# A change to a kernel

A Trainium2 kernel in Tile. Each change is traced through the code before it is run; then its result is given, and at the end why.

## The inputs

The reference program's inputs, by name, type and shape:

~~~text
x: float32 [1, 128, 256]
ctx_768: float32 [1, 12544, 192]
L0_xattn_Wq: float32 [256, 256]
L0_xattn_bq: float32 [256]
L0_xattn_Wk: float32 [192, 256]
L0_xattn_bk: float32 [256]
L0_xattn_Wv: float32 [192, 256]
L0_xattn_bv: float32 [256]
L0_xattn_W1: float32 [256, 512]
L0_xattn_b1: float32 [512]
L0_xattn_W2: float32 [512, 256]
L0_xattn_b2: float32 [256]
L0_attn_c_attn_w: float32 [256, 768]
L0_attn_c_attn_b: float32 [768]
L0_attn_c_proj_w: float32 [256, 256]
L0_attn_c_proj_b: float32 [256]
L0_ffn_Wg: float32 [256, 8]
L0_ffn_bg: float32 [8]
L0_ffn_W1: float32 [8, 256, 1024]
L0_ffn_b1: float32 [8, 1024]
L0_ffn_W2: float32 [8, 1024, 256]
L0_ffn_b2: float32 [8, 256]
L1_xattn_Wq: float32 [256, 1024]
L1_xattn_Wk: float32 [192, 1024]
L1_xattn_Wv: float32 [192, 1024]
L1_xattn_Wo: float32 [1024, 256]
L1_xattn_bo: float32 [256]
L1_attn_W: float32 [256, 256]
L1_ffn_router_kernel_DE: float32 [256, 8]
L1_ffn_kernel_gating_EDF: float32 [8, 256, 512]
L1_ffn_kernel_up_EDF: float32 [8, 256, 512]
L1_ffn_kernel_down_EFD: float32 [8, 512, 256]
~~~

## The kernel

This version passes the check below. Parts that the changes do not touch are left out, as marked.

~~~python
from contextlib import ExitStack, contextmanager
import concourse.bass as bass
import concourse.tile as tile
from concourse import mybir
from concourse.masks import make_identity
from concourse._compat import with_exitstack
F32 = mybir.dt.float32
AF = mybir.ActivationFunctionType
ALU = mybir.AluOpType
AX = mybir.AxisListType
P = 128
D = 256
C = 192
SK = 12544
NH = 16
NE = 8
KB = 512
SB = 1024
# ... lines 19 to 25 left out
def perceiver(ctx: ExitStack, tc: tile.TileContext, a: dict, out: bass.AP):
    nc = tc.nc
    const = ctx.enter_context(tc.tile_pool(name="const", bufs=1))
    ring = ctx.enter_context(tc.tile_pool(name="ring", bufs=RING))
    xp = ctx.enter_context(tc.tile_pool(name="xp", bufs=2))
    small = ctx.enter_context(tc.tile_pool(name="small", bufs=4))
    banks = {}
    @contextmanager
    def psum_pool(name, w):
        with tc.tile_pool(name=name, bufs=2, space=bass.MemoryType.PSUM) as pool:
            banks["pool"], banks["w"] = pool, w
            yield pool
    def ps_s(name):
        return banks["pool"].tile([P, 2, KB], F32, tag="s", name=name)
    def ps_w(name):
        return banks["pool"].tile([P, KB], F32, tag="w", name=name, bufs=banks["w"])
    def slot(name):
# ... lines 43 to 48 left out
    ps_wide, ps_t, ps_mm = ps_s, ps_w, ps_w
# ... lines 50 to 54 left out
    def context_weight(pool, name, ap):
        n = ap.shape[1]
        lo = pool.tile([P, n], F32, tag=name + "_lo", name=name + "_lo")
        hi = pool.tile([P, n], F32, tag=name + "_hi", name=name + "_hi")
        nc.sync.dma_start(lo, ap[0:P, :])
        nc.sync.dma_start(hi[0:64, :], ap[P:C, :])
        nc.sync.dma_start(hi[64:P, :], ap[P:C, :])
        return lo, hi
    ident = const.tile([P, P], F32, name="ident")
    make_identity(nc, ident)
    ones = const.tile([P, P], F32, name="ones")
# ... lines 66 to 94 left out
    def add_row(ps, off, n, start=False, rows=rows):
# ... lines 96 to 99 left out
    def layernorm(x, name, bank=None):
        stats = small.tile([P, nc.vector.BN_STATS_DIM], F32, tag="bnst", name=name + "_st")
        nc.vector.bn_stats(stats, x)
        mv = small.tile([P, nc.vector.BN_AGGR_DIM], F32, tag="bnmv", name=name + "_mv")
        nc.vector.bn_aggr(mv, stats)
        std = small.tile([P, 1], F32, tag="std", name=name + "_std")
        nc.scalar.activation(std, mv[:, 1:2], AF.Sqrt, bias=eps)
        if bank is None:
            table(AF.Exp, name + "_table")
        rstd = small.tile([P, 1], F32, tag="rstd", name=name + "_rstd")
        nc.vector.reciprocal(rstd, std)
        xn = xp.tile([P, D], F32, tag="xn", name=name)
        nc.vector.tensor_scalar(xn, x, mv[:, 0:1], rstd, ALU.subtract, ALU.mult)
        return xn, transposed(xp, xn, 2, name + "T", tag="xnT", bank=bank)
    def transposed(pool, t, n, name, tag, bank=None, **kw):
        tT = pool.tile([P, n, P], F32, tag=tag, name=name, **kw)
        for g in range(0, n, 4):
            m = min(4, n - g)
            pt = ps_t(f"{name}_ps{g}") if bank is None else bank
            for i in range(m):
                nc.tensor.transpose(pt[:, i * P : (i + 1) * P], t[:, (g + i) * P : (g + i + 1) * P], ident)
            nc.vector.tensor_copy(tT[:, g : g + m, :].rearrange("p c n -> p (c n)"), pt[:, : m * P])
        return tT
    def residual(x, ps, name):
        y = xp.tile([P, D], F32, tag="x", name=name)
        nc.vector.tensor_tensor(y, ps, x, ALU.add)
        return y
    def normalised(pool, acc, hd, name):
        rden = small.tile([P, NH], F32, tag="rden", name=name + "_rden")
        nc.vector.reciprocal(rden, acc[:, :, hd])
        o = pool.tile([P, NH, hd], F32, tag="o", name=name)
        nc.vector.tensor_tensor(
            o, acc[:, :, 0:hd], rden.unsqueeze(2).to_broadcast([P, NH, hd]), ALU.mult
        )
        return o.rearrange("p h d -> p (h d)")
    NS = (SK + SB - 1) // SB
    def load_context(pool, name, s, bufs, queue=None, place=None):
        k0 = s * SB
        n = min(SB, SK - k0)
        h = n // 2
        if place is None:
            lo = pool.tile([P, SB], F32, tag="ctx_lo", name=name + "_lo", bufs=bufs)
            hi = pool.tile([P, SB // 2], F32, tag="ctx_hi", name=name + "_hi", bufs=bufs)
        else:
            lo, hi = place(name + "_lo"), place(name + "_hi")
        queue = queue or nc.sync
        queue.dma_start(lo[:, :n], a["ctxT"][0:P, k0 : k0 + n])
        for r in range(2):
            queue.dma_start(
# ... lines 149 to 166 stand in the diff
        def tiled():
            for kc in range(h // P):
                ks = slice(kc * P, (kc + 1) * P)
# ... lines 170 to 185 stand in the diff
            nc.tensor.transpose(pt[:, i * P : (i + 1) * P], src[:, i, :], ident)
        return pt[:, : m * P].rearrange("p (m q) -> p m q", q=P)
    def spread_column(dst, col):
        nc.tensor.transpose(dst, col.to_broadcast([P, P]), ident)
    def evacuated(i, dst, src):
        if i:
            nc.scalar.copy(dst, src)
        else:
            nc.vector.tensor_copy(dst, src)
    def router(logits, name, then=None):
        nmax = small.tile([P, 1], F32, tag="r_nmax", name=name + "_nmax")
        nc.vector.tensor_reduce(nmax, logits, AX.X, ALU.max, negate=True)
        pr = small.tile([P, NE], F32, tag="r_e", name=name + "_e")
        nc.scalar.activation(pr, logits, AF.Exp, bias=nmax)
        tot = small.tile([P, 1], F32, tag="r_tot", name=name + "_tot")
        nc.vector.tensor_reduce(tot, pr, AX.X, ALU.add)
        rtot = small.tile([P, 1], F32, tag="r_rtot", name=name + "_rtot")
        nc.vector.reciprocal(rtot, tot)
        if then is not None:
            table(then, name + "_table")
        prob = small.tile([P, NE], F32, tag="r_p", name=name + "_p")
        nc.vector.tensor_scalar(prob, pr, rtot, None, ALU.mult)
        best = []
        for i in range(2):
            m = small.tile([P, 1], F32, tag=f"r_m{i}", name=f"{name}_m{i}")
            nc.vector.tensor_reduce(m, prob, AX.X, ALU.max)
            at = small.tile([P, NE], F32, tag=f"r_at{i}", name=f"{name}_at{i}")
            nc.vector.scalar_tensor_tensor(at, prob, m, rank, ALU.is_equal, ALU.mult)
            first = small.tile([P, 1], F32, tag=f"r_first{i}", name=f"{name}_first{i}")
            nc.vector.tensor_reduce(first, at, AX.X, ALU.max)
            oh = small.tile([P, NE], F32, tag=f"r_oh{i}", name=f"{name}_oh{i}")
            nc.vector.tensor_scalar(oh, at, first, None, ALU.is_equal)
            best.append((m, oh))
            if i == 0:
                rest = small.tile([P, NE], F32, tag="r_rest", name=name + "_rest")
                nc.vector.scalar_tensor_tensor(rest, oh, -2.0, prob, ALU.mult, ALU.add)
                prob = rest
        return best
    def combined(best, ws, scale, name):
        w = small.tile([P, NE], F32, tag="r_w", name=name + "_w")
        nc.vector.tensor_scalar(w, best[0][1], ws[0], None, ALU.mult)
        w2 = small.tile([P, NE], F32, tag="r_w2", name=name + "_w2")
        nc.vector.scalar_tensor_tensor(w2, best[1][1], ws[1], w, ALU.mult, ALU.add)
        w3 = small.tile([P, NE], F32, tag="r_w3", name=name + "_w3")
        nc.vector.tensor_scalar(w3, w2, scale, None, ALU.mult)
        return w3
    with tc.tile_pool(name="l0w", bufs=1) as lw:
        x = xp.tile([P, D], F32, tag="x", name="x0")
        nc.sync.dma_start(x, a["x"][0])
        xwk = context_weight(lw, "xwk", a["L0_xattn_Wk"])
# ... lines 236 to 238 left out
        with tc.tile_pool(name="l0x", bufs=1) as work, ExitStack() as ps0:
            pp = ps0.enter_context(psum_pool("ps0", 2))
            AHEAD, LAG = 4, 13
            NV = 5
# ... lines 243 to 245 left out
            first = [t % per_octet % 10 == 0 for t in range(len(groups))]
# ... lines 247 to 253 left out
            kTs, ps, mx, spreads, kept, os, deferred = {}, {}, {}, {}, {}, {}, {}
            vs = [work.tile([P, 8, 152], F32, name=f"x0_v{i}") for i in range(NV)]
# ... lines 256 to 263 left out
            ctxs = {}
# ... lines 265 to 284 left out
            def pieces(t):
# ... lines 286 to 292 left out
                lo, hi, h = ctxs[m]
# ... lines 294 to 297 left out
                def keys_out(r, src):
                    dst = kTs[m][:, r * h : (r + 1) * h]
# ... lines 300 to 303 left out
                def values_out(r, src):
                    n = h // P
                    dst = v[:, r * n : (r + 1) * n, 0:136].rearrange("p k (h d) -> p k h d", d=17)[:, :, :, 0:16]
                    evacuated(filling, dst, src[:, :h].rearrange("p (k h d) -> p k h d", h=8, d=16))
                def first_half(kind, make, w, evacuate):
                    bank = spare if kind == "v" and m < 2 else None
                    unit = make(f"x0_{kind}{m}", w, ctxs[m], j, bank)
                    tiled, whole, out = work_of[kind]
# ... lines 312 to 328 left out
            def scores(t):
                m, g = groups[t]
                st = [ps_s(f"x0_s{t}_{k}") for k in range(2)]
                for c in range(2):
                    ks = slice((2 * g + c) * P, (2 * g + c + 1) * P)
                    for i in range(4):
                        rs = slice(32 * i, 32 * i + 32)
# ... lines 336 to 358 left out
            def fold(b):
                spreads[b] = work.tile([P, 4, 256], F32, tag="spread", name=f"x0_spread{b}", bufs=2)
                for k in (1, 0):
                    dst, m = spreads[b][:, 2 * k : 2 * k + 2], mx[b][:, k].rearrange("p a (c n) -> p a c n", c=2)
                    if last_of[b] - start_of[b] < 9:
                        nc.vector.tensor_reduce(dst, m.rearrange("p a c n -> p a n c"), AX.X, ALU.max)
                    else:
                        nc.vector.tensor_tensor(dst, m[:, :, 0], m[:, :, 1], ALU.max)
            def range_maximum(b):
                for k in (1, 0):
                    free = last_of[b] + 1 - LAG + 2 >= start_of[b] - 1
                    pt = bank_m(f"x0_mt{b}_1") if k and free else ps_w(f"x0_mt{b}_{k}")
# ... lines 371 to 395 left out
            def shift(engine, t, k, banks, by):
                if banks.stop > banks.start:
                    v = ps[t][k].rearrange("p (a c n) -> p a c n", a=2, c=2)[:, banks]
                    n = banks.stop - banks.start
                    engine.tensor_tensor(v, v, by[:, banks].unsqueeze(2).to_broadcast([P, n, 2, 256]), ALU.add)
# ... lines 401 to 406 left out
            def exponent(t, k):
                nc.scalar.activation(ps[t][k], ps[t][k], AF.Exp)
            def attend(t):
                m, g = groups[t]
                b = range_of[t]
                if first[t]:
                    os[b] = bank_o(f"x0_o{b}")
                p = ps.pop(t)
                v = vs[m % NV]
                for c in range(2):
                    for u in range(2):
                        for i in range(4):
                            n0 = KB * (i % 2) + 256 * c + P * u
                            nc.tensor.matmul(
                                os[b][32 * i : 32 * i + 32, u * P : (u + 1) * P],
                                v[:, 2 * g + c, 17 * (2 * i + u) : 17 * (2 * i + u) + 32],
                                p[i // 2][:, n0 : n0 + P],
                                start=(first[t] and c == 0 and u == 0), stop=(last[t] and c == 1),
                                skip_group_check=True,
                            )
# ... lines 427 to 430 left out
            def gather(b, oT):
                pt = turned(ps_w(f"x0_ot{b}"), oT)
# ... lines 433 to 452 left out
            with tc.manual_schedule():
                tiled, whole, k_out = pieces(0)
# ... lines 455 to 457 left out
                _, xnT = layernorm(x, "ln0", early[:, 0])
# ... lines 459 to 462 left out
                for t in range(len(groups) + LAG + 1):
# ... lines 464 to 485 left out
                    ahead = [f for n in behind(t) for f in pieces(n)]
# ... lines 487 to 512 left out
            with tc.manual_schedule():
# ... lines 514 to 522 left out
                def load_pair(n):
                    hi = slot(f"k0_hi{n}")
                    for s in range(n, min(n + 2, NS)):
                        k0, h = s * SB, min(SB, SK - s * SB) // 2
                        lo = slot(f"k0_lo{s}")
# ... lines 528 to 534 left out
                def first_keys():
                    for s in range(NS):
                        h = pairs[s][2]
                        pk, tiled, whole = project_keys(f"k0_{s}", kw, pairs[s], 0)
# ... lines 539 to 545 left out
                steps = first_keys()
# ... lines 547 to 592 left out
                _, xnT = layernorm(x, "ln1")
# ... lines 594 to 599 left out
        with tc.tile_pool(name="l0a", bufs=1) as work, tc.manual_schedule():
# ... lines 601 to 619 left out
            pv = ps_mm("a0_pv")
# ... lines 621 to 628 left out
            for g in range(2):
                for u in range(2):
                    for i in range(4):
                        rs = slice(32 * i, 32 * i + 32)
# ... lines 633 to 635 left out
            ps = []
# ... lines 637 to 679 left out
    lw = ctx.enter_context(tc.tile_pool(name="l1w", bufs=1))
    wg = weight(lw, "wg", a["L0_ffn_Wg"])
    awT = weight(lw, "awT", a["L1_attn_WT"])
# ... lines 683 to 685 left out
    with tc.tile_pool(name="l0f", bufs=2) as work, tc.manual_schedule():
        experts[2] = expert_weights(2)
        _, xnT = layernorm(x, "ln2")
# ... lines 689 to 702 left out
        def between(e, st):
            hb = work.tile([P, 8, P], F32, tag="hb", name=f"f0_hb{e}")
            b1 = cols[:, COL_B1 + 8 * e : COL_B1 + 8 * e + 8]
            nc.vector.tensor_tensor(hb, st, b1.unsqueeze(2).to_broadcast([P, 8, P]), ALU.add)
# ... lines 707 to 709 left out
        def down(e, hT):
            w2 = experts[e][1]
            py = ps_mm(f"f0_py{e}")
            for f in range(8):
                nc.tensor.matmul(py[:, :D], hT[:, f, :], w2[f // 4][:, f % 4, :], start=(f == 0), stop=(f == 7))
# ... lines 715 to 717 left out
        den = small.tile([P, 1], F32, tag="den", name="f0_den")
        nc.vector.tensor_scalar(den, best[0][0], best[1][0], 1e-6, ALU.add, ALU.add)
        rden = small.tile([P, 1], F32, tag="rden1", name="f0_rden")
# ... lines 721 to 723 left out
        for e in range(NE):
# ... lines 725 to 729 left out
            if e == 0:
                pt = ps_t("f0_weT_ps")
                nc.tensor.transpose(pt[0:NE, 0:P], we, ident)
                weT = lw.tile([NE, P], F32, name="f0_weT")
                nc.vector.tensor_copy(weT, pt[0:NE, 0:P])
            py = down(e, hT)
            if e == 0:
                pb = ps_mm("f0_pb")
                nc.tensor.matmul(pb[:, :D], weT, b2, start=True, stop=True)
                x = residual(x, pb[:, :D], "x3_b")
            if e + 3 < NE:
                experts[e + 3] = expert_weights(e + 3)
            elif e == NE - 1:
                load_pair(10)
                load_pair(12)
            y = xp.tile([P, D], F32, tag="x", name=f"x3_{e}")
            nc.vector.scalar_tensor_tensor(y, py[:, :D], we[:, e : e + 1], x, ALU.mult, ALU.add)
# ... lines 747 to 754 stand in the diff
        ctxs, kTs, vs, ps, mx, sums, spreads, os = {}, {}, {}, {}, {}, {}, {}, {}
        folded, negm, final, ywo = {}, {}, {}, []
        qT = work.tile([P, 8, P], F32, name="x1_qT")
        with tc.manual_schedule():
            ywq = [slot_weight(f"ywq{c}", a["L1_xattn_Wq"][c * P : (c + 1) * P]) for c in range(2)]
            fill(2)
            _, xnT = layernorm(x, "ln3")
            fill(1)
            def queries(j0, j1):
                pq = ps_mm(f"x1_pq{j0}")
                for j in range(j0, j1):
                    for c in range(2):
                        nc.tensor.matmul(
                            pq[:, (j - j0) * P : (j - j0 + 1) * P], ywq[c][:, 0, j * P : (j + 1) * P],
                            xnT[:, c, :], start=(c == 0), stop=(c == 1),
                        )
                nc.vector.tensor_scalar(
                    qT[:, j0:j1, :].rearrange("p j n -> p (j n)"), pq[:, : (j1 - j0) * P], 0.125, None, ALU.mult
                )
            queries(0, 1)
        oT = work.tile([P, 8, P], F32, name="x1_oT")
        def tiles_of(s):
# ... lines 777 to 808 stand in the diff
            for i, (c0, n) in enumerate(tiles_of(s)):
                st = ps_s(f"x1_s{t}_{i}")
                for c in range(n):
                    ks = slice((c0 + c) * P, (c0 + c + 1) * P)
                    for u in range(2):
                        rs = slice(64 * u, 64 * u + 64)
                        nc.tensor.matmul(
                            st[:, u, c * P : (c + 1) * P], kTs[t][rs, ks], qT[rs, j, :], start=True, stop=True
                        )
                sts.append(st[:, :, : n * P])
# ... lines 819 to 821 left out
        def keeping(t, sts):
            j, s = periods[t]
            ps[t] = [slot(f"x1_p{t}_{i}") for i in range(len(sts))]
            if s == 0:
                mx[j] = work.tile([P, 2, KB], F32, tag="mx", name=f"x1_mx{j}")
            def copy(i):
                nc.scalar.copy(scores_kept(ps[t][i], sts[i].shape[2] // P), sts[i])
            def maximum(i):
# ... lines 830 to 832 left out
                old = scores_kept(ps[t][0], 4) if s == 0 else mx[j][:, :, : n * P]
                nc.vector.tensor_tensor(mx[j][:, :, : n * P], sts[i], old, ALU.max)
            def first_maximum(i):
                if s or i:
                    n = sts[i].shape[2] // P
                    m = mx[j][:, :, : n * P]
                    old = scores_kept(ps[t][0], 4) if s == 0 else m
                    nc.vector.tensor_tensor(m, scores_kept(ps[t][i], n), old, ALU.max)
            return copy, maximum if j else first_maximum
        def keep(t, sts, between=None):
# ... lines 843 to 849 left out
            if between is not None:
# ... lines 851 to 855 left out
        def fold(j):
            folded[j] = work.tile([P, 2, P], F32, tag="folded", name=f"x1_folded{j}")
            nc.vector.tensor_reduce(folded[j], mx[j].rearrange("p a (c q) -> p a q c", q=P), AX.X, ALU.max)
        def pass_maximum(j):
            pt = turned(ps_w(f"x1_mt{j}"), folded[j])
            negm[j] = small.tile([P, 2], F32, tag="negm", name=f"x1_negm{j}")
            nc.vector.tensor_reduce(negm[j], pt, AX.X, ALU.max, negate=True)
        def pass_spread(j):
            spreads[j] = work.tile([P, 2, P], F32, tag="spread", name=f"x1_spread{j}", bufs=2)
            if j == PASSES - 1:
                final["sums"] = ps_s("x1_sums")
                final["both"] = ps_s("x1_both")
            pb = ps_w(f"x1_mb{j}")
            final["spread"] = pb
# ... lines 870 to 873 left out
        def once(*what):
            new = what not in done
            done.add(what)
            return new
        def shift(t, i, beside=False):
            j, s = periods[t]
            tiles = tiles_of(s)
            if i >= len(tiles) or not once("shift", t, i):
                return
            n = tiles[i][1]
            v = ps[t][i].rearrange("p (a c q) -> p a c q", a=2, q=P)[:, :, :n, :]
            engine, by = nc.gpsimd, spreads[j]
            if beside:
                engine, by = nc.vector, final["spread"][:, : 2 * P].rearrange("p (u q) -> p u q", q=P)
            engine.tensor_tensor(v, v, by.unsqueeze(2).to_broadcast([P, 2, n, P]), ALU.add)
        def shifted(t):
            j, s = periods[t]
            for i in range(2):
                shift(t, i, j == PASSES - 1 and (i == 0 or s == 0))
        def exponent(t, i):
            tiles = tiles_of(periods[t][1])
            if i < len(tiles) and once("exponent", t, i):
                v = scores_kept(ps[t][i], tiles[i][1])
                nc.scalar.activation(v, v, AF.Exp)
# ... lines 898 to 907 stand in the diff
                    for u in range(2):
                        us = slice(64 * u, 64 * u + 64)
                        n0 = KB * u + c * P
                        nc.tensor.matmul(
                            o[us, 0:P], vs[t][:, c0 + c, us], p[:, n0 : n0 + P],
                            start=(c0 + c == 0 and (s == 0 or not whole)),
                            stop=(c0 + c == total - 1 and (s == NS - 1 or not whole)), skip_group_check=True,
                        )
            return o
        def added(t, i):
# ... lines 918 to 921 left out
            p, n = ps[t][i], tiles[i][1]
            if j == PASSES - 1:
                total = final["sums"]
                if s == NS - 1:
# ... lines 926 to 929 left out
                if (s, i) == (NS - 2, len(tiles) - 1):
                    sums[j] = work.tile([P, 2, KB], F32, tag="wide", name="x1_allsums")
                nc.vector.tensor_tensor(sums.get(j, total), scores_kept(p, n), total, ALU.add)
                return
            v = p.rearrange("p (a c q) -> p a q c", a=2, q=P)[:, :, :, :n]
            part = work.tile([P, 2, P], F32, tag="part", name=f"x1_part{t}_{i}", bufs=3)
            nc.vector.tensor_reduce(part, v, AX.X, ALU.add)
# ... lines 937 to 939 left out
            total = work.tile([P, 2, P], F32, tag="sums", name=f"x1_sums{t}_{i}", bufs=3)
            nc.gpsimd.tensor_tensor(total, sums[j], part, ALU.add)
            sums[j] = total
        def attended(t, o):
# ... lines 944 to 946 left out
            if s == 0:
                os[j] = work.tile([P, P], F32, tag="o", name=f"x1_oacc{j}", bufs=2)
                nc.vector.tensor_copy(os[j], o[:, 0:P])
            else:
                nc.vector.tensor_tensor(os[j], o[:, 0:P], os[j], ALU.add)
        def pass_end(j):
            pd = ps_w(f"x1_den{j}")
            parts = [(sums[j], c) for c in range(sums[j].shape[2] // P)]
            if j == PASSES - 1:
                n = tiles_of(NS - 1)[0][1]
                parts += [(scores_kept(ps[NP - 1][0], n), c) for c in range(n)]
            for i, (part, c) in enumerate(parts):
                for u in range(2):
                    nc.tensor.matmul(
                        pd[64 * u : 64 * u + 64, 0:P], ones[:, 0:64], part[:, u, c * P : (c + 1) * P],
                        start=(i == 0), stop=(i == len(parts) - 1), skip_group_check=True,
                    )
            if j < PASSES - 1:
                nc.vector.reciprocal(pd[:, 0:P], pd[:, 0:P])
                nc.vector.tensor_tensor(oT[:, j, :], os[j], pd[:, 0:P], ALU.mult)
            else:
                os[j] = work.tile([P, P], F32, tag="o", name=f"x1_rden{j}", bufs=2)
                nc.vector.reciprocal(os[j], pd[:, 0:P])
        def projected(j0, j1):
            for j in range(j0, j1):
                nc.tensor.matmul(
                    final["both"][:, 1, :D], oT[:, j, :], ywo[j // 4][:, j % 4, :], start=(j == 0), stop=False
                )
        through = []
        queue = []
        def two_periods(t):
            at = periods[t][1]
            ends, ends_later, begins = at == NS - 1, at == NS - 2, at == 0
            b = [t - LAG, t + 1 - LAG]
            nx = [u + 2 for u in b]
            j = periods[t][0] - begins
            def taken(u, o):
                attended(u, o)
                if periods[u][1] == NS - 1:
                    through.append(periods[u][0])
            def summed(n, *new):
                queue.extend((u, i) for u in new for i in range(len(tiles_of(periods[u][1]))))
# ... lines 989 to 994 stand in the diff
            for u, o in os_:
# ... lines 996 to 1001 stand in the diff
                for u in nx[: 1 if ends_later else 2]:
                    shifted(u)
# ... lines 1004 to 1011 stand in the diff
                if begins:
                    maximum(1)
                    copy(1)
# ... lines 1015 to 1053 stand in the diff
                else:
                    maximum(0)
# ... lines 1056 to 1087 stand in the diff
            copy(0)
            if begins or ends:
                exponents(nx[1])
            if begins:
                summed(0, nx[1])
            if len(sts) == 2:
# ... lines 1094 to 1101 stand in the diff
        with tc.manual_schedule():
            for t in range(NP + LAG):
                if t in PAIRED:
                    if (t - PAIRED[0]) % 2 == 0:
                        two_periods(t)
                    continue
                before, live = t - LAG, t < NP
                e = before + 1
                end = live and periods[t][1] == NS - 1
                if before == NP - 1:
                    pass_end(PASSES - 1)
                o = attend(before) if 0 <= before else None
                if 0 < t <= NP and periods[t - 1][1] == NS - 1:
                    pass_spread(periods[t - 1][0])
                if t == NP + 1:
                    context(t)
                    ywo.extend(
# ... lines 1119 to 1128 stand in the diff
                k = keys(t + 1) if NS <= t + 1 < NP else None
                if t < NS:
# ... lines 1131 to 1140 stand in the diff
                    shifted(e + 1)
                late = 0 <= e < NP and periods[e][1] < 2
                if 0 <= e < NP and not late:
                    exponents(e)
                    if e == NP - 1:
                        table(AF.Sqrt, "ln4_table0")
                if o is not None:
                    added(before, 0)
                    if not end:
                        added(before, 1)
# ... lines 1151 to 1163 stand in the diff
                    fill(2 if t < 4 else 1)
                if t in (5, 7):
                    queries(*((1, 5) if t == 5 else (5, 8)))
                if end:
                    fold(periods[t][0])
# ... lines 1169 to 1185 stand in the diff
                    if end:
# ... lines 1187 to 1196 stand in the diff
            projected(PASSES - 1, PASSES)
# ... lines 1198 to 1204 stand in the diff
        for c in range(2):
            nc.tensor.matmul(ps[:, :P], xnT[:, c, :], xnT[:, c, :], start=(c == 0), stop=(c == 1))
        nmax = small.tile([P, 1], F32, tag="s_nmax", name="a1_nmax")
        nc.vector.tensor_reduce(nmax, ps[:, :P], AX.X, ALU.max, negate=True)
        nb = small.tile([P, 1], F32, tag="s_nb", name="a1_nb")
        nc.vector.tensor_scalar(nb, nmax, 1.0 / 16.0, None, ALU.mult)
        ex = work.tile([P, P], F32, name="a1_e")
        nc.scalar.activation(ex, ps[:, :P], AF.Exp, bias=nb, scale=1.0 / 16.0)
        table(AF.Sqrt, "ln5_table0")
        tot = small.tile([P, 1], F32, tag="s_tot", name="a1_tot")
        nc.vector.tensor_reduce(tot, ex, AX.X, ALU.add)
        rtot = small.tile([P, 1], F32, tag="s_rtot", name="a1_rtot")
# ... lines 1217 to 1245 stand in the diff
        for c in range(2):
            nc.tensor.matmul(pl[:, :NE], xnT[:, c, :], wr[:, c, :], start=(c == 0), stop=(c == 1))
        gu = [
            [slot_weight(f"f1_{k}{e}", a[f"L1_ffn_kernel_{k}_EDF"][e]) for k in ("gating", "up")]
            + [slot_weight(f"f1_wd{e}", a["L1_ffn_kernel_down_EFD"][e])]
            for e in range(NE)
        ]
        def up(e, st, i):
            for f in range(4):
                fs = slice(f * P, (f + 1) * P)
                for c in range(2):
# ... lines 1257 to 1263 left out
        def fused(e, st, act):
            fuse = work.tile([P, 4, P], F32, tag="fuse", name=f"f1_fuse{e}")
            nc.vector.tensor_tensor(fuse.rearrange("p f n -> p (f n)"), st[:, 1, :], act, ALU.mult)
# ... lines 1267 to 1271 left out
        dif = small.tile([P, 1], F32, tag="dif", name="f1_dif")
        nc.vector.tensor_tensor(dif, best[1][0], best[0][0], ALU.subtract)
        e2 = small.tile([P, 1], F32, tag="e2", name="f1_e2")
        nc.scalar.activation(e2, dif, AF.Exp)
        table(AF.Silu, "f1_table")
        den = small.tile([P, 1], F32, tag="den", name="f1_den")
        nc.vector.tensor_scalar(den, e2, 1.0, None, ALU.add)
        rden = small.tile([P, 1], F32, tag="rden1", name="f1_rden")
# ... lines 1280 to 1282 left out
        for e in range(NE):
# ... lines 1284 to 1288 left out
            py = ps_mm(f"f1_py{e}")
            for f in range(4):
                nc.tensor.matmul(py[:, :D], fuse[:, f, :], gu[e][2][:, f, :], start=(f == 0), stop=(f == 3))
            y = xp.tile([P, D], F32, tag="x", name=f"x6_{e}")
            nc.vector.scalar_tensor_tensor(y, py[:, :D], we[:, e : e + 1], x, ALU.mult, ALU.add)
# ... lines 1294 to 1338 left out
~~~

## The check

Each version is built for the chip and then run in the instruction-level simulator with its race detector on. The run must end, and the outputs must be finite and agree with the reference within bounds. A version can fail by a data race, a semaphore race, a deadlock, NaN or inf, wrong values, a read of memory that it has not written, or a refusal by the build. The simulator fills memory that was never written with NaN and refuses most reads of bytes that still belong to an earlier tile. Tile gives a tile its slot at its first write; tiles of one tag take their slots in the order in which the code first writes them, while other ready work may be reordered; a deadlock over slots is found when the kernel is built. The race detector takes semaphore waits and drains, with what follows from them, as order. Queue order serves between TensorE's matmuls and transposes, except in the row-tile case below; on another engine it does not order a compute instruction's write after an earlier compute instruction's read, whatever the distance. It also counts as data races, when nothing orders them, two engines on one PSUM bank and 32-partition quadrant, reads included; two matmuls from different row tiles of one tiling mode into one bank and quadrant; and two Pool instructions in which different Q7 cores both read or both write the same 16 partitions, the cores being counted from each operand's start partition. A wait on an engine's compute instruction covers its earlier compute instructions. Most reads of SBUF or PSUM bytes last written under another tensor's name are refused, padding included.

## Change 1, to the kernel above

~~~diff
--- before.py
+++ after.py
@@ -149,18 +149,18 @@
                 hi[64 * r : 64 * r + 64, :h], a["ctxT"][P:C, k0 + r * h : k0 + (r + 1) * h]
             )
         return lo, hi, h
-    def project_keys(name, wk, cx, j, bank=None, ahead=True):
+    def project_keys(name, wk, cx, j, bank=None):
         lo, hi, h = cx
         ps = [(bank or ps_w)(f"{name}_{r}") for r in range(2)]
         js = slice(j * P, (j + 1) * P)
         def tiled():
             for r in range(2):
                 rs = slice(64 * r, 64 * r + 64)
-                nc.tensor.matmul(ps[r][:, :h], wk[1][rs, js], hi[rs, :h], start=ahead, stop=not ahead)
+                nc.tensor.matmul(ps[r][:, :h], wk[1][rs, js], hi[rs, :h], start=True, stop=False)
         def whole(r):
-            nc.tensor.matmul(ps[r][:, :h], wk[0][:, js], lo[:, r * h : (r + 1) * h], start=not ahead, stop=ahead)
+            nc.tensor.matmul(ps[r][:, :h], wk[0][:, js], lo[:, r * h : (r + 1) * h], start=False, stop=True)
         return ps, tiled, whole
-    def project_values(name, wv, cx, j, bank=None, ahead=True):
+    def project_values(name, wv, cx, j, bank=None):
         lo, hi, h = cx
         ps = [(bank or ps_w)(f"{name}_{r}") for r in range(2)]
         js = slice(j * P, (j + 1) * P)
@@ -170,16 +170,46 @@
                 for r in range(2):
                     rs = slice(64 * r, 64 * r + 64)
                     nc.tensor.matmul(
-                        ps[r][:, ks], hi[rs, ks], wv[1][rs, js], start=(ahead and kc == 0), stop=not ahead,
+                        ps[r][:, ks], hi[rs, ks], wv[1][rs, js], start=(kc == 0), stop=False,
                         skip_group_check=True,
                     )
         def whole(r):
             for kc in range(h // P):
                 nc.tensor.matmul(
                     ps[r][:, kc * P : (kc + 1) * P], lo[:, r * h + kc * P : r * h + (kc + 1) * P],
-                    wv[0][:, js], start=(not ahead and kc == 0), stop=ahead, skip_group_check=True,
+                    wv[0][:, js], start=False, stop=True, skip_group_check=True,
                 )
         return ps, tiled, whole
+    def load_rows(t, ap):
+        nc.sync.dma_start(t, ap.rearrange("(c p) n -> p c n", p=64))
+    def load_context_rows(pool, name, s, bufs):
+        k0 = s * SB
+        h = min(SB, SK - k0) // 2
+        t = pool.tile([P, 3, KB], F32, tag="ctx", name=name, bufs=bufs)
+        for r in range(2):
+            load_rows(t[64 * r : 64 * r + 64, :, :h], a["ctxT"][:, k0 + r * h : k0 + (r + 1) * h])
+        return t, h
+    def project_keys_in_rows(name, w, cx):
+        t, h = cx
+        ps = [ps_w(f"{name}_{r}") for r in range(2)]
+        def go(i):
+            for r in range(2):
+                rs = slice(64 * r, 64 * r + 64)
+                nc.tensor.matmul(ps[r][:, :h], w[rs, i, :], t[rs, i, :h], start=(i == 0), stop=(i == 2))
+        return ps, go
+    def project_values_in_rows(name, w, cx):
+        t, h = cx
+        ps = [ps_w(f"{name}_{r}") for r in range(2)]
+        def go(i):
+            for kc in range(h // P):
+                ks = slice(kc * P, (kc + 1) * P)
+                for r in range(2):
+                    rs = slice(64 * r, 64 * r + 64)
+                    nc.tensor.matmul(
+                        ps[r][:, ks], t[rs, i, ks], w[rs, i, :], start=(i == 0 and kc == 0), stop=(i == 2),
+                        skip_group_check=True,
+                    )
+        return ps, go
     def turned(pt, src):
         m = src.shape[1]
         for i in range(m):
@@ -747,8 +777,18 @@
             x = y
             hT = nextT
     with tc.tile_pool(name="l1x", bufs=1) as work:
-        ywk = context_weight(work, "ywk", a["L1_xattn_Wk"])
-        ywv = context_weight(work, "ywv", a["L1_xattn_Wv"])
+        weights = {}
+        def load_pass_weight(kind, j):
+            if j < NH // 2 and (kind, j) not in weights:
+                t = work.tile([P, 3, P], F32, tag="yw" + kind, name=f"yw{kind}{j}", bufs=2)
+                for r in range(2):
+                    load_rows(t[64 * r : 64 * r + 64], a["L1_xattn_W" + kind][:, j * P : (j + 1) * P])
+                weights[kind, j] = t
+        def pass_weight(kind, j):
+            load_pass_weight(kind, j + 1)
+            return weights[kind, j]
+        load_pass_weight("k", 1)
+        load_pass_weight("v", 0)
         PASSES, LAG = NH // 2, NS + 1
         periods = [(j, s) for j in range(PASSES) for s in range(NS)]
         NP = len(periods)
@@ -777,32 +817,31 @@
             n = min(SB, SK - s * SB) // P
             return [(0, 4), (4, 4)] if n == 8 else [(0, n)]
         def context(t):
-            place = slot if t >= NP and (t - NP) % 3 == 2 else None
-            ctxs[t] = load_context(work, f"x1_ctx{t}", (t + 1) % NS, 2, place=place)
-        def keys(t, ahead=True):
+            ctxs[t] = load_context_rows(work, f"x1_ctx{t}", (t + 1) % NS, 3)
+        def keys(t):
             j, s = periods[t]
             kTs[t] = work.tile([P, SB], F32, tag="kT", name=f"x1_kT{t}", bufs=2)
             cx = ctxs[t - 1]
-            h = cx[2]
-            pk, tiled, whole = project_keys(f"x1_k{t}", ywk, cx, j, ahead=ahead)
+            h = cx[1]
+            pk, go = project_keys_in_rows(f"x1_k{t}", pass_weight("k", j), cx)
             def out(r):
                 dst = kTs[t][:, r * h : (r + 1) * h]
                 if r:
                     nc.scalar.copy(dst, pk[r][:, :h])
                 else:
                     nc.vector.tensor_copy(dst, pk[r][:, :h])
-            return tiled, whole, out
-        def values(t, ahead=True):
+            return go, out
+        def values(t):
             j, s = periods[t]
             vs[t] = work.tile([P, 8, P], F32, tag="v", name=f"x1_v{t}", bufs=3)
             cx = ctxs[t + LAG - 2]
-            n = cx[2] // P
-            pv, tiled, whole = project_values(f"x1_v{t}", ywv, cx, j, ahead=ahead)
+            n = cx[1] // P
+            pv, go = project_values_in_rows(f"x1_v{t}", pass_weight("v", j), cx)
             def out(r):
                 nc.scalar.copy(
                     vs[t][:, r * n : (r + 1) * n, :].rearrange("p k d -> p (k d)"), pv[r][:, : n * P]
                 )
-            return tiled, whole, out
+            return go, out
         def scores(t):
             j, s = periods[t]
             sts = []
@@ -898,10 +937,10 @@
         def exponents(t):
             for i in range(2):
                 exponent(t, i)
-        def attend(t, bank=None):
+        def attend(t):
             j, s = periods[t]
             whole = j == PASSES - 1
-            o = final["both"][:, 0] if whole else ps_w(f"x1_o{t}") if bank is None else bank
+            o = final["both"][:, 0] if whole else ps_w(f"x1_o{t}")
             total = sum(n for c0, n in tiles_of(s))
             for p, (c0, n) in zip(ps[t], tiles_of(s)):
                 for c in range(n):
@@ -989,6 +1028,12 @@
                 while queue and n:
                     added(*queue.pop(0))
                     n -= 1
+            def whole(f, *steps):
+                for i in steps or range(3):
+                    f[0](i)
+            def out(f):
+                for r in range(2):
+                    f[1](r)
             os_ = [(u, attend(u)) for u in b[: 1 if begins else 2] if u >= 0]
             over = list(through)
             through.clear()
@@ -996,6 +1041,8 @@
                 taken(u, o)
             for i in over:
                 pass_end(i)
+            if begins:
+                fold(j)
             context(t)
             context(t + 1)
             if not ends and not begins:
@@ -1004,8 +1051,7 @@
             kTs[t] = kTs.get(t) or firstk[t]
             sts = scores(t)
             k, v = keys(t + 1), values(t + 1 - NS)
-            k[0]()
-            v[0]()
+            whole(k)
             copy, maximum = keeping(t, sts)
             copy(0)
             if begins or ends:
@@ -1015,39 +1061,28 @@
                 else:
                     maximum(0)
                     fold(j)
-                for f in k[1:]:
-                    for r in range(2):
-                        f(r)
+                out(k)
                 pass_maximum(j)
-                v[1](0)
+                whole(v, 0)
                 pass_spread(j)
-                v[1](1)
-                for r in range(2):
-                    v[2](r)
-                first, second = (b[1], nx) if begins else (nx[0], nx[1:])
-                shift(first, 0, True)
-                shift(first, 1)
-                for u in second:
-                    shifted(u)
-                exponents(first)
-                if begins:
-                    summed(2, first)
-                    exponents(nx[0])
-                    summed(1, nx[0])
-                else:
-                    summed(3, first)
+                whole(v, 1, 2)
+                out(v)
+                first = [(u, i) for u in (b[1:] + nx if begins else nx) for i in range(2)]
+                for i in (0, 2):
+                    shift(*first[i], True)
+                for u, i in first:
+                    shift(u, i)
+                for u, i in first[:2]:
+                    exponent(u, i)
             else:
-                for f in (k, v):
-                    for r in range(2):
-                        f[1](r)
+                whole(v)
                 if ends_later:
-                    k[2](1)
-                    for r in range(2):
-                        v[2](r)
+                    k[1](1)
+                    out(v)
                 maximum(1)
                 copy(1)
                 if ends_later:
-                    k[2](0)
+                    k[1](0)
                     maximum(0)
                     exponents(nx[0])
                     summed(3, nx[0])
@@ -1056,32 +1091,32 @@
                     if len(queue) > 1:
                         summed(1)
                     exponent(nx[0], 0)
-                    for r in range(2):
-                        k[2](r)
+                    out(k)
                     exponent(nx[0], 1)
-                    for r in range(2):
-                        v[2](r)
+                    out(v)
                     exponents(nx[1])
                     summed(3, *nx)
-            k, v = keys(t + 2, False), values(t + 2 - NS, False)
-            for f in (k, v):
-                for r in range(2):
-                    f[1](r)
+            k, v = keys(t + 2), values(t + 2 - NS)
+            whole(k)
+            if ends:
+                summed(2, nx[0])
+                exponent(nx[1], 0)
+                out(k)
+                summed(1, nx[1])
+            elif begins:
+                summed(2, b[1])
+                exponent(nx[0], 0)
+                out(k)
+                exponent(nx[0], 1)
+                summed(1, nx[0])
+            else:
+                out(k)
+            whole(v)
             if begins:
-                late = attend(b[1], ps_s(f"x1_o{b[1]}")[:, 0])
-            k[0]()
-            v[0]()
-            if ends:
-                exponent(nx[1], 0)
-            for r in range(2):
-                k[2](r)
-            for r in range(2):
-                v[2](r)
-            if begins:
-                taken(b[1], late)
-            if ends:
-                summed(1, nx[1])
-            else:
+                o = attend(b[1])
+                taken(b[1], o)
+            out(v)
+            if not begins and not ends and at != NS - 3:
                 summed(1)
             sts = scores(t + 1)
             copy, maximum = keeping(t + 1, sts)
@@ -1094,8 +1129,6 @@
                 maximum(1)
                 copy(1)
             maximum(0)
-            if ends_later:
-                fold(j)
             for u in b:
                 ps.pop(u, None)
         PAIRED = range(NS - 1, NP - 2)
@@ -1119,10 +1152,6 @@
                         slot_weight(f"ywo{i}", a["L1_xattn_Wo"][512 * i : 512 * i + 512]) for i in range(2)
                     )
                 if t == NP + 3:
-                    for c in range(2):
-                        nc.tensor.matmul(
-                            final["both"][:, 1, D : 2 * D], ones, awT[:, c, :], start=(c == 0), stop=(c == 1)
-                        )
                     projected(0, PASSES - 1)
                 if t != NP + 1 and (NS <= t + 1 < NP or 0 <= e + 1 < NP):
                     context(t)
@@ -1131,10 +1160,6 @@
                     kTs[t] = firstk[t]
                 v = values(e + 1) if 0 <= e + 1 < NP else None
                 sts = scores(t) if live else None
-                if v:
-                    if k:
-                        k[0]()
-                    v[0]()
                 if 0 <= e < NP and periods[e][1] == 0:
                     shifted(e)
                 if 0 <= e + 1 < NP and periods[e + 1][1]:
@@ -1151,13 +1176,15 @@
                     attended(before, o)
                 short = k and v and periods[t + 1][1] == NS - 1
                 def evicted():
-                    k[2](1)
+                    k[1](1)
                     for r in range(2):
-                        v[2](r)
+                        v[1](r)
+                def whole(f):
+                    for i in range(3):
+                        f[0](i)
                 if short:
-                    for f in (k, v):
-                        for r in range(2):
-                            f[1](r)
+                    whole(k)
+                    whole(v)
                 if live:
                     keep(t, sts, evicted if short else None)
                 if t < NS:
@@ -1169,17 +1196,16 @@
                 if late:
                     exponents(e)
                 if short:
-                    k[2](0)
+                    k[1](0)
                 elif k and v:
+                    whole(k)
                     for r in range(2):
                         k[1](r)
-                    for r in range(2):
-                        k[2](r)
                 final_v = v and t == NP - 1
                 if final_v:
-                    for f in v[1:]:
-                        for r in range(2):
-                            f(r)
+                    whole(v)
+                    for r in range(2):
+                        v[1](r)
                 if end:
                     pass_maximum(periods[t][0])
                 if o is not None:
@@ -1187,10 +1213,9 @@
                         added(before, 1)
                     del ps[before]
                 if v and not short and not final_v:
+                    whole(v)
                     for r in range(2):
                         v[1](r)
-                    for r in range(2):
-                        v[2](r)
                 if 0 < before and periods[before - 1][1] == NS - 1:
                     pass_end(periods[before - 1][0])
             nc.vector.tensor_tensor(oT[:, PASSES - 1, :], final["both"][:, 0, 0:P], os[PASSES - 1], ALU.mult)
@@ -1198,7 +1223,9 @@
             py = final["both"][:, 1]
             add_row(py[:, :D], ROW_BO, D)
             x = residual(x, py[:, :D], "x4")
-            wsum = final["both"][:, 1, D : 2 * D]
+            pc = ps_mm("a1_pc")
+            for c in range(2):
+                nc.tensor.matmul(pc[:, :D], ones, awT[:, c, :], start=(c == 0), stop=(c == 1))
     with tc.tile_pool(name="l1a", bufs=1) as work, tc.manual_schedule():
         xn, xnT = layernorm(x, "ln4")
         ps = ps_mm("a1_ps")
@@ -1217,29 +1244,30 @@
         nc.vector.reciprocal(rtot, tot)
         pr = work.tile([P, P], F32, name="a1_p")
         nc.vector.tensor_scalar(pr, ex, rtot, None, ALU.mult)
-        vac = work.tile([P, P], F32, name="a1_vac")
-        nc.vector.scalar_tensor_tensor(vac, pr, 0.01, pr, ALU.is_lt, ALU.mult)
-        vs = small.tile([P, 1], F32, tag="s_vs", name="a1_vs")
-        nc.vector.tensor_reduce(vs, vac, AX.X, ALU.add)
         sp = work.tile([P, P], F32, name="a1_sp")
-        nc.vector.tensor_tensor(sp, pr, vac, ALU.subtract)
+        nc.vector.scalar_tensor_tensor(sp, pr, 0.01, pr, ALU.is_ge, ALU.mult)
+        pt = ps_t("a1_spT_ps")
+        nc.tensor.transpose(pt[:, 0:P], sp, ident)
         ss = small.tile([P, 1], F32, tag="s_ss", name="a1_ss")
         nc.vector.tensor_reduce(ss, sp, AX.X, ALU.add)
         ss1 = small.tile([P, 1], F32, tag="s_ss1", name="a1_ss1")
         nc.vector.tensor_scalar(ss1, ss, 1e-9, None, ALU.add)
         rs = small.tile([P, 1], F32, tag="s_rs", name="a1_rs")
         nc.vector.reciprocal(rs, ss1)
-        spn = work.tile([P, P], F32, name="a1_spn")
-        nc.vector.tensor_scalar(spn, sp, rs, None, ALU.mult)
-        spT = transposed(work, spn, 1, "a1_spT", tag="spT")
+        spT = work.tile([P, P], F32, name="a1_spT")
+        nc.vector.tensor_copy(spT, pt[:, 0:P])
         pa = ps_mm("a1_pa")
-        nc.tensor.matmul(pa[:, :D], spT[:, 0, :], xn, start=True, stop=True)
-        x = residual(x, pa[:, :D], "x5a")
+        nc.tensor.matmul(pa[:, :D], spT, xn, start=True, stop=True)
+        vac = work.tile([P, P], F32, name="a1_vac")
+        nc.gpsimd.tensor_tensor(vac, pr, sp, ALU.subtract)
+        vs = small.tile([P, 1], F32, tag="s_vs", name="a1_vs")
+        nc.vector.tensor_reduce(vs, vac, AX.X, ALU.add)
         vs1 = small.tile([P, 1], F32, tag="s_vs1", name="a1_vs1")
         nc.vector.tensor_scalar(vs1, vs, 0.01, None, ALU.mult)
-        y = xp.tile([P, D], F32, tag="x", name="x5")
-        nc.vector.scalar_tensor_tensor(y, wsum, vs1, x, ALU.mult, ALU.add)
-        x = y
+        y = xp.tile([P, D], F32, tag="x", name="x5a")
+        nc.vector.scalar_tensor_tensor(y, pc[:, :D], vs1, x, ALU.mult, ALU.add)
+        x = xp.tile([P, D], F32, tag="x", name="x5")
+        nc.vector.scalar_tensor_tensor(x, pa[:, :D], rs, y, ALU.mult, ALU.add)
     with tc.tile_pool(name="l1f", bufs=2) as work, tc.manual_schedule():
         _, xnT = layernorm(x, "ln5")
         pl = ps_mm("f1_pl")
~~~

### Trace

1. The hunks in order.
- `project_keys`, `project_values`: `ahead` is dropped and the `ahead=True` flags are fixed.
- New `load_rows`, `load_context_rows` (tag `ctx`, [128,3,512]), and two projections in 64-row tiles into two `ps_w` banks.
- `ywk`, `ywv` become per-pass tiles, tags `ywk`/`ywv`, [128,3,128], `bufs=2`; `("k",1)` and `("v",0)` are loaded first.
- `context` uses 3 bufs and no ring slot; `keys`, `values` return `(go, out)`.
- `attend` loses `bank`.
- `two_periods`: `fold(j)` moves to `begins`; shifts, exponents, sums and tag `w` traffic are reordered.
- Single-period loop: the `ones`×`awT` matmul leaves `both`; `whole` replaces the split calls.
- `pc` is a new `w` tile written at the end of `l1x`.
- `l1a`: `sp`, `vac` on GpSimd, `pt`, `pa`, `x5a`, `x5`.

2. Projection arithmetic. C=192 as `(c p)` with p=64 gives c=3, row 64c+p, in both weight and context, so `go(0..2)` contracts all 192 channels. Half r sits on partitions 64r. Row tiles r=0,1 write `ps[0]`, `ps[1]`, different banks. In values, `start=(i == 0 and kc == 0)` clears the bank's bits once; kc 1..3 overwrite at i=0 and accumulate at i=1,2, the idiom of the Trainium skill, PSUM page. For s=12: h=128, and only `:h` is loaded and read.

3. Weights. NS=13, NP=104, LAG=14, PAIRED = 12..101, pairs at even t. The first `keys(13)` has j=1: it loads k2 and returns k1. `values(0)` returns v0. A third tile, k3, is first written at `keys(26)`, traced in pair t=24 after the matmuls of `keys(25)`, the last readers of k1, so the slot frees. v2 loads at `values(13)`, after `values(12)`, likewise.

4. Context slots. Pair t loads ctx t and t+1; `keys(t+1)` and `values(t+1-NS)` read `ctxs[t]` (t-12+12), the second pair `ctxs[t+1]`. Both are read within the pair, and 3 slots cover two. SBUF per partition before: ctx 12288 + weights 16384 = 28672 B. After: 3×6144 + 4×1536 = 24576 B. Space shrinks.

5. Is `fold` still done once per pass, before `pass_maximum`? Pair starts: t=12 at=12 (`ends`, j=0, folds inside), t=24 at=11 (`ends_later`), t=26 at=0 (`begins`, j=1). The fold of pass 1 moves from the end of t=24 to the start of t=26, ahead of `maximum(1)` with s=0, which writes the next `mx`. `mx[1]` is complete by then. Pass 7 ends at t=103 in the single loop, by `if end: fold`.

6. Does `ends` or `begins` read unshifted scores? `ends` at t=12: b=[-2,-1], nx=[0,1]; all four tiles are shifted, nx[0] exponentiated, nx[1] by `exponent(nx[1], 0)` and the trailing `exponents(nx[1])`. `begins` at t=26: b=[12,13], nx=[14,15]; six tiles shifted, 13 exponentiated, then 14, then 15. `shift(*first[i], True)` reads `final["spread"]`, the `pb` bank. Between `pass_spread` and those reads no `w` tile is newly first written: `pv` was opened by `whole(v, 0)`.

7. Sum queue. At t=12: `summed(2, 0)` adds both tiles of period 0, exponentiated already. `summed(1, 1)` adds (1,0), after `exponent(nx[1], 0)`; (1,1) stays queued. Normal pairs add up to 1+3+1 against 4 new. At at=10 (t=36): b=[22,23], nx=[24,25], three tiles (24,0),(24,1),(25,0), as period 25 has one tile; `summed(3, *nx)` plus the optional one drains the queue when at most one was carried. The skipped `summed(1)` would find it empty. At `begins`, `summed(2, b[1])` and `summed(1, nx[0])` follow their exponents, and `summed(0, nx[1])` enqueues. At t=24, `summed(3, nx[0])` takes a carried entry and (12,0); pass 0 ends through `taken(12)` at t=26, fully summed.

8. Tag `w` slots. The count for `l1x` is set in left-out lines. A bound follows from the old code: `k[0]()`, `v[0]()` wrote four `w` tiles before any `out`, so w ≥ 4. With 8 banks and `s` at `bufs=2` × 2 banks, w = 4 if `scores` shares that pool. In new `ends`/`begins`: pk0, pk1 are evacuated by `out(k)`; `mt` is read by the reduce; pv0, pv1 and `pb` make three live tiles. In the normal branch without `ends_later`: four tiles, evacuated after `maximum(1)`, `copy(1)`, whose scores were issued before `whole(k)`. Second half of `begins`: pk evacuated, pv0, pv1, then `o`, three live. `taken` copies `o` on VectorE without needing `out(v)`. No cycle forms.

9. Single loop. t<12 has neither k nor v (e+1 = t-12). At t=102: k=`keys(103)`, s=12, v=`values(90)`, so `short`. `whole(k)`, `whole(v)` take four slots; `o` = `attend(88)` is released by `attended(before, o)`, printed before `short`. At t=103: `final_v` runs `whole(v)` and evacuates before `pass_maximum`. At t=104: `pass_spread(7)` writes `pb`, which `shifted` keeps reading while j=7. Each later period up to t=115 first-writes pv0, pv1 of tag `w`. `pb` holds one slot until its last reader; three remain, and each pv pair is evacuated in its own period. The old code held the same `pb` with two pv tiles per period, and `whole(v)` at the period's end shortens their life. At t=104 `attend(90)` also takes a `w` tile, freed by `attended`.

10. `both[:, 1]`. With the `awT` matmul gone, `projected(0, 7)` opens the bank with `start=(j == 0)`. `both[:, 0]` is the other bank. No reader of `D : 2 * D` remains.

11. `pc` crosses from `l1x` into `l1a`. It is a `w` tile of the PSUM pool. The old `wsum`, a view of `final["both"]` from the same `banks["pool"]`, was read in `l1a`, and the new tile `a1_ps` was taken from that pool there, so that pool outlives `l1x`, which owns only SBUF `work`. While `pc` lives, first writes of `w` are: `ln4T_ps0`, `a1_ps`, `a1_spT_ps`, `a1_pa`. With `pc` that is five tiles on four slots. `ln4T_ps0` is released after its copy to `xnT`, so `a1_pa` takes that slot, given allocation from the free pool. Were slots strictly rotating, `pa` would need the slot of `pc`; its reader, the `x5a` instruction, needs `vs1` from `vac`, none of which depends on `pa`, and VectorE's first read of `pa` comes after `x5a`. Either way it resolves.

12. `l1a` values. `sp` = pr·[pr ≥ 0.01] equals the old `pr - vac`; `vac` = pr − sp. `rs` is per query row, and the rows of `pa` are queries, so scaling after the matmul equals scaling before. GpSimd operands `vac`, `pr`, `sp` are all SBUF and start at partition 0. Each `scalar_tensor_tensor` has one PSUM tensor input, within the limit that the Trainium skill, PSUM page, sets.

13. Tag `x`, `bufs=2`: x4 is live, `x5a` takes the other slot, and `x5` takes the slot of x4 after `x5a` and `ln4` have read it. `xn` has its own tag.

14. Weighing. No printed line gives a fault. The remaining risks are a slot cycle on `w` or the ring under `manual_schedule`, since `keep` and lines 918 to 921 and 926 to 929 are left out, and the lifetime of `pc`. The riskiest new access is the read of `pc[:, :D]` in `l1a`; it is closed by the `x5a` instruction standing before the reader of `pa` and needing nothing from it. The forecast is a pass.

Verdict before the run: it passes the check (chance of passing: 66 in 100).

### Result

The version passed the check. It also gave the right result on a Trainium2 chip.

## Why change 1 passed

A near version failed with a data race:

~~~text
PsumBankConflict: PSUM bank conflict (core 0): PE WRITE(x1_k13_1_6180) and the earlier PE WRITE(x1_k13_1_6180) both use PSUM bank 2, partitions 0-31, and nothing orders them: the earlier instruction is PE instruction #3583 and engine PE is only synchronized with PE instructions through #3569. PSUM collision: two Tensor Engine matmuls from different row tiles (stationary operands at SBUF partitions 64 and 0, tiling mode 64x128) write the same PSUM bank quadrant (partitions 0-127 and 0-127) without ordering. The PE array runs different row tiles of one tiling mode concurrently; on trn2 this is NRT error 1004 (PSUM_COLLISION) at 4 or more fp32 columns per matmul and silently wrong sums at 1-2 c [cut]
~~~

From that version to this one (the hunks that bear on the fault; one other is left out):

~~~diff
--- before.py
+++ after.py
@@ -181,31 +181,33 @@
                 )
         return ps, tiled, whole
-    def in_row_tiles(name, w, cx, matmul):
-        lo, hi, h = cx
+    def load_rows(t, ap):
+        nc.sync.dma_start(t, ap.rearrange("(c p) n -> p c n", p=64))
+    def load_context_rows(pool, name, s, bufs):
+        k0 = s * SB
+        h = min(SB, SK - k0) // 2
+        t = pool.tile([P, 3, KB], F32, tag="ctx", name=name, bufs=bufs)
+        for r in range(2):
+            load_rows(t[64 * r : 64 * r + 64, :, :h], a["ctxT"][:, k0 + r * h : k0 + (r + 1) * h])
+        return t, h
+    def project_keys_in_rows(name, w, cx):
+        t, h = cx
         ps = [ps_w(f"{name}_{r}") for r in range(2)]
-        def step(i):
-            for kc in matmul(h):
-                for u in range(2):
-                    us = slice(64 * u, 64 * u + 64)
-                    r = 1 - u if i == 1 else u
-                    src = hi[us] if i == 2 else lo[us, r * h : (r + 1) * h]
-                    args = ps[r], w[i == 2][us], src, kc
-                    yield args, i == 0 and kc == 0, i == 2
-        return ps, step
-    def project_keys_in_rows(name, wk, cx, j):
-        h = cx[2]
-        js = slice(j * P, (j + 1) * P)
-        ps, step = in_row_tiles(name, wk, cx, lambda h: [0])
         def go(i):
-            for (dst, w, src, _), start, stop in step(i):
-                nc.tensor.matmul(dst[:, :h], w[:, js], src[:, :h], start=start, stop=stop)
+            for r in range(2):
+                rs = slice(64 * r, 64 * r + 64)
+                nc.tensor.matmul(ps[r][:, :h], w[rs, i, :], t[rs, i, :h], start=(i == 0), stop=(i == 2))
         return ps, go
-    def project_values_in_rows(name, wv, cx, j):
-        js = slice(j * P, (j + 1) * P)
-        ps, step = in_row_tiles(name, wv, cx, lambda h: range(h // P))
+    def project_values_in_rows(name, w, cx):
+        t, h = cx
+        ps = [ps_w(f"{name}_{r}") for r in range(2)]
         def go(i):
-            for (dst, w, src, kc), start, stop in step(i):
+            for kc in range(h // P):
                 ks = slice(kc * P, (kc + 1) * P)
-                nc.tensor.matmul(dst[:, ks], src[:, ks], w[:, js], start=start, stop=stop, skip_group_check=True)
+                for r in range(2):
+                    rs = slice(64 * r, 64 * r + 64)
+                    nc.tensor.matmul(
+                        ps[r][:, ks], t[rs, i, ks], w[rs, i, :], start=(i == 0 and kc == 0), stop=(i == 2),
+                        skip_group_check=True,
+                    )
         return ps, go
     def turned(pt, src):
@@ -776,6 +778,16 @@
             hT = nextT
     with tc.tile_pool(name="l1x", bufs=1) as work:
-        ywk = context_weight(work, "ywk", a["L1_xattn_Wk"])
-        ywv = context_weight(work, "ywv", a["L1_xattn_Wv"])
+        weights = {}
+        def load_pass_weight(kind, j):
+            if j < NH // 2 and (kind, j) not in weights:
+                t = work.tile([P, 3, P], F32, tag="yw" + kind, name=f"yw{kind}{j}", bufs=2)
+                for r in range(2):
+                    load_rows(t[64 * r : 64 * r + 64], a["L1_xattn_W" + kind][:, j * P : (j + 1) * P])
+                weights[kind, j] = t
+        def pass_weight(kind, j):
+            load_pass_weight(kind, j + 1)
+            return weights[kind, j]
+        load_pass_weight("k", 1)
+        load_pass_weight("v", 0)
         PASSES, LAG = NH // 2, NS + 1
         periods = [(j, s) for j in range(PASSES) for s in range(NS)]
@@ -806,12 +818,11 @@
             return [(0, 4), (4, 4)] if n == 8 else [(0, n)]
         def context(t):
-            place = slot if t >= NP and (t - NP) % 3 == 2 else None
-            ctxs[t] = load_context(work, f"x1_ctx{t}", (t + 1) % NS, 2, place=place)
+            ctxs[t] = load_context_rows(work, f"x1_ctx{t}", (t + 1) % NS, 3)
         def keys(t):
             j, s = periods[t]
             kTs[t] = work.tile([P, SB], F32, tag="kT", name=f"x1_kT{t}", bufs=2)
             cx = ctxs[t - 1]
-            h = cx[2]
-            pk, go = project_keys_in_rows(f"x1_k{t}", ywk, cx, j)
+            h = cx[1]
+            pk, go = project_keys_in_rows(f"x1_k{t}", pass_weight("k", j), cx)
             def out(r):
                 dst = kTs[t][:, r * h : (r + 1) * h]
~~~

The weakest place is the new three-step projection in 64-row tiles. The message states the rule: matmuls from different row tiles of one tiling mode may not write one PSUM bank quadrant without ordering. The Trainium skill, PSUM page, agrees, and reports error 1004 on trn2.

In `project_keys_in_rows` and `project_values_in_rows` one index picks both the rows and the bank: `rs = slice(64 * r, 64 * r + 64)` and `ps[r]`. Bank r therefore receives only row tile r for i = 0, 1, 2. `load_rows` makes this possible: key half r gets all 192 channels on its own 64 partitions, as 3 chunks of 64, and the weight is loaded onto both halves.

The near version kept the `lo`/`hi` layout and used `r = 1 - u if i == 1 else u`. In `keys(13)`, `x1_k13_1` is written from partition 64 at i=0, from partition 0 at i=1 and from 64 at i=2. The message names that tile and partitions 64 and 0 but not the steps; the i=0 and i=1 matmuls are the likely pair.

The `tiled` matmuls kept in `project_keys` are protected the same way, `rs` and `ps[r]` sharing r, and their `whole` matmul uses all 128 rows, another tiling mode.

The trace in hindsight. The forecast was right. Step 2 decided it: "Row tiles r=0,1 write `ps[0]`, `ps[1]`, different banks", with one r for all three i. Step 14 ranked `pc` as riskiest; the near run points to the row tiles.

Step 7 is false in saying that the queue drains at t=36 and that "The skipped `summed(1)` would find it empty". One entry, (23,1), is carried into that pair, so `if len(queue) > 1` does not fire, and `summed(3, *nx)` leaves (25,0) queued. `summed(2, nx[0])` adds it at t=38, before `pass_end(1)` at t=40, so the sum is still complete. Step 12 overstates "Each `scalar_tensor_tensor` has one PSUM tensor input": the one that writes `sp` has none, which is also within the limit.

Steps 7, 8, 9 and 11 rested on left-out lines: `added`, `keep`, the `w` count and the PSUM pool's scope. The successful build settles the slot-cycle doubt and the lifetime of `pc`; the correct values settle the sum queue.

To carry over. When a contraction is split into row-tiled matmuls of one tiling mode, list for each PSUM bank the start partition of every stationary operand over all accumulation steps. Each bank quadrant must see one row tile of that tiling mode unless a wait or an explicit drain separates the writes.
